# A change to a kernel

A Trainium2 kernel in raw Bass. Each change is traced through the code before it is run; then its result is given, and at the end why.

## The inputs

From the reference program:

~~~python
kernel_name = 'mk_prb_d1_jaxref_r8_866db7'
~~~

The reference program's inputs, by name, type and shape:

~~~text
L0_attn_x: float32 [8, 512, 128]
L0_attn_w_qkv: float32 [128, 3072]
L0_attn_w_out: float32 [1024, 128]
L0_attn_b_out: float32 [128]
L0_attn_logit_scale: float32 [16, 1, 1]
L0_ffn_Wqkv: float32 [6, 128, 3072]
L0_ffn_q_scale: float32 [6, 64]
L0_ffn_k_scale: float32 [6, 64]
L0_ffn_Wo: float32 [6, 1024, 128]
L0_ffn_ln_g: float32 [6, 128]
L0_ffn_ln_b: float32 [6, 128]
L0_ffn_W1: float32 [6, 128, 682]
L0_ffn_b1: float32 [6, 682]
L0_ffn_W2: float32 [6, 341, 128]
L0_ffn_b2: float32 [6, 128]
~~~

## The kernel

This version passes the check below. Parts that the changes do not touch are left out, as marked.

~~~python
from contextlib import ExitStack
import numpy as np
import concourse.bass as bass
from concourse import mybir
P = 128
ALU = mybir.AluOpType
ACT = mybir.ActivationFunctionType
F32 = mybir.dt.float32
I32 = mybir.dt.int32
BF16 = mybir.dt.bfloat16
X = mybir.AxisListType.X
DIM = 128
H, DH = 16, 64
PAIRS = H // 2
INNER = H * DH
WIN = 32
KEYS = 2 * WIN
SEQ = 512
NU = SEQ // P
NW = P // WIN
# ... lines 21 to 24 left out
FH = int(DIM * 4 * 2 / 3)
CH = [P, P, FH - 2 * P]
NC = len(CH)
ONES_ROW = 96
# ... lines 29 to 32 left out
def build(nc, x_in, consts, a_logit, a_bout, a_wqk, a_wv, a_wo, l_wqk, l_wv, l_wo, l_scale, l_w1, l_w2, l_small, out):
    NB = x_in.shape[0]
    L = l_w1.shape[0]
    NBLK = NB * NU
    x_dram = x_in.rearrange("b (k p) d -> p (b k) d", p=P)
    out_dram = out.rearrange("b (k p) d -> b p k d", p=P)
    with ExitStack() as ctx:
        def sb(name, shape, dt=F32):
            return ctx.enter_context(nc.sbuf_tensor(name, shape, dt))
        credits = {}
        def sem(name, credit=0):
            s = ctx.enter_context(nc.semaphore(name))
            credits[name] = (s, credit)
            return s
        def at(name, n):
            return n + credits[name][1]
# ... lines 49 to 51 left out
        xsT = sb("xsT", [P, WIN + SEQ + 1])
        xdup = sb("xdup", [P, NW, 2, KEYS])
        xw = sb("xw", [P, NU, NW, DIM])
        qk = sb("qk", [P, 2 * INNER])
        sq = sb("sq", [P, 2 * INNER])
        t12 = sb("t12", [P, 4 * INNER])
        qn = sb("qn", [P, 2 * INNER])
        qT = sb("qT", [P, PAIRS, P])
        kpad = sb("kpad", [P, H, WIN + SEQ])
        es = sb("es", [P, INNER])
        pn = sb("pn", [P, INNER])
        pT = sb("pT", [P, PAIRS, P])
# ... lines 64 to 67 left out
        mh = sb("mh", [P, H, DIM])
        cst = sb("cst", [P, P + 2 * KEYS])
        tab = sb("tab", [P, 2, NU, 2, DH])
        tabl = sb("tabl", [P, 2, NU, 2, DH])
        qks = sb("qks", [P, 2, DH])
        mask = sb("mask", [P, 2, H // 2, KEYS], BF16)
        identb = sb("identb", [P, P], BF16)
        onesd = sb("onesd", [P, P])
        ss = sb("ss", [P, 2 * H])
        c15 = sb("c15", [P, 2 * H])
        rn = sb("rn", [P, 2 * H])
        rt = sb("rt", [P, 2 * H])
        mx = sb("mx", [P, H])
        den = sb("den", [P, H])
        rden = sb("rden", [P, H])
# ... lines 83 to 99 left out
        w2 = sb("w2", [P, NC, DIM])
# ... lines 101 to 103 left out
        ident = cst[:, 0:P]
        t1 = t12[:, 0:2 * INNER]
        t2 = t12[:, 2 * INNER:4 * INNER]
        kflat = kpad[:].rearrange("p h c -> p (h c)")
        qTA = kflat[:, 0:PAIRS * SEQ].rearrange("p (h c) -> p h c", h=PAIRS)
        kTA = kflat[:, PAIRS * SEQ:2 * PAIRS * SEQ].rearrange("p (h c) -> p h c", h=PAIRS)
        pTA = t12[:].rearrange("p (s k q) -> p s k q", s=2, k=NU)
        eA = es[:].rearrange("p (s k) -> p s k", s=2)
        yA = y[:].rearrange("p h c -> p (h c)")
        xnb = pn[:, 0:SEQ]
        xnn = qT[:].rearrange("p h c -> p (h c)")[:, 0:SEQ]
        qkA, sqA = (qk[:], t1), (sq[:], t2)
        qnA = (qn[:], xw[:].rearrange("p u w d -> p (u w d)"))
        xnT = xsT[:, WIN:WIN + SEQ]
        fin = qk[:, 0:SEQ]
        fT = qk[:, SEQ:2 * SEQ]
        fdg = qk[:, 2 * SEQ:3 * SEQ]
        fd = sq[:, 0:SEQ]
        fsq = sq[:, SEQ:2 * SEQ]
        fxn = sq[:, 2 * SEQ:3 * SEQ]
        fg = t12[:, 0:2 * SEQ].rearrange("p (s c) -> p s c", s=2)
        ps = ctx.enter_context(nc.psum_tensor("ps", [P, 8 * 512], F32))
        def bank(n, w=1):
# ... lines 127 to 132 stand in the diff
        s_wf = sem("s_wf")
        s_wqs = sem("s_wqs")
        s_avg = sem("s_avg")
        s_mask = sem("s_mask")
        s_row = sem("s_row")
# ... lines 138 to 144 left out
        l_gs = sem("l_gs")
        l_rs = sem("l_rs")
# ... lines 147 to 174 left out
        a_ysb = sem("a_ysb")
        a_o = sem("a_o")
        a_b = sem("a_b")
        a_acc = sem("a_acc", 1)
        l_xin = sem("l_xin")
# ... lines 180 to 202 stand in the diff
        l_e = sem("l_e")
        l_den = sem("l_den")
        l_rd = sem("l_rd")
# ... lines 206 to 215 stand in the diff
        f_b = sem("f_b")
        f_bs = sem("f_bs")
        f_in = sem("f_in")
        f_xt = sem("f_xt", 1)
        f_T = sem("f_T")
# ... lines 221 to 229 left out
        f_h = sem("f_h", 2)
        f_o = sem("f_o", 2)
        f_x = sem("f_x", 2)
        s_fin = sem("s_fin")
        s_out = sem("s_out")
# ... lines 235 to 255 stand in the diff
            return ap.rearrange("p (h d) -> p h d", h=n)
        def newton(pool, done, count, root, half, tmp):
            for step in range(RS_POOL):
                to, a, b, op = ((tmp, root, root, ALU.mult), (tmp, tmp, half, ALU.mult),
                                (tmp, c15[:], tmp, ALU.subtract), (root, root, tmp, ALU.mult))[step % 4]
                if step:
                    pool.wait_ge(done, count * RS_POOL + step)
                nc.gpsimd.tensor_tensor(to, a, b, op).then_inc(done, 1)
        def rsqrt(src, dst, tmp, calls, pre, const):
# ... lines 265 to 270 left out
            link(nc.vector.tensor_scalar(src[1], src[0], const, None, pre))
            v = src[1]
            link(nc.vector.tensor_scalar(dst.bitcast(I32), v.bitcast(I32), -0.5, float(0x5F3759DF), ALU.mult, ALU.add))
            for _ in range(3):
                link(nc.vector.scalar_tensor_tensor(out=tmp, in0=dst, scalar=-0.5, in1=dst, op0=ALU.mult, op1=ALU.mult))
                link(nc.vector.tensor_tensor(tmp, tmp, v, ALU.mult))
                link(nc.vector.scalar_tensor_tensor(out=dst, in0=tmp, scalar=1.5, in1=dst, op0=ALU.add, op1=ALU.mult))
        block = ctx.enter_context(nc.Block())
        @block.sync
        def _(sp):
            for s, credit in credits.values():
                if credit:
                    sp.sem_inc(s, credit)
            sp.dma_start(cst[:], consts[:, 0:P + 2 * KEYS]).then_inc(s_ld, 16)
            sp.dma_start(sc[:], a_logit.partition_broadcast(P)).then_inc(s_ld, 16)
            sp.dma_start(boutb[:], a_bout.partition_broadcast(P)).then_inc(s_ld, 16)
            sp.dma_start(tab[:].rearrange("p a b c d -> p (a b c d)"), consts[:, P + 2 * KEYS:]).then_inc(s_ld, 16)
            for b in range(NB):
                sp.dma_start(acc[:, b * SEQ:(b + 1) * SEQ].rearrange("p (k d) -> p k d", k=NU),
                             x_dram[:, b * NU:(b + 1) * NU, :]).then_inc(s_ld, 16)
            def attention_weights(wqk_dram, wv_dram, wo_dram):
                sp.dma_start(wqk[:], wqk_dram).then_inc(s_wa, 16)
                sp.dma_start(wv[:].rearrange("p h d -> p (h d)"), wv_dram).then_inc(s_wa, 16)
                sp.dma_start(wo[:].rearrange("p h d -> p (h d)"), wo_dram).then_inc(s_wa, 16)
# ... lines 295 to 298 left out
            def ffn_weights(l):
                sp.dma_start(w1[:], layer_row(l_w1, l)).then_inc(s_wf, 16)
                sp.dma_start(w2[:].rearrange("p c d -> p (c d)"), layer_row(l_w2, l)).then_inc(s_wf, 16)
                sp.dma_start(sm[:], layer_row(l_small, l)).then_inc(s_wf, 16)
                sp.dma_start(qks[:].rearrange("p a d -> p (a d)"),
                             l_scale[bass.ds(l, 1)].rearrange("a n -> (a n)").partition_broadcast(P)).then_inc(s_wqs, 16)
            attention_weights(a_wqk, a_wv, a_wo)
            ffn_weights(0)
            sp.wait_ge(a_pj, 2 * NBLK)
            sp.wait_ge(s_m, 1)
# ... lines 309 to 315 stand in the diff
            with sp.Fori(0, NB) as b:
                sp.wait_ge(s_fin, b + 1)
                sp.dma_start(out_dram[bass.ds(b, 1)].rearrange("b p k d -> p (b k) d"),
                             x[:, bass.ds(b * SEQ, SEQ)].rearrange("p (k d) -> p k d", k=NU)).then_inc(s_out, 16)
            sp.wait_ge(s_out, 16 * NB)
        @block.gpsimd
        def _(pool):
            nc.gpsimd.memset(onesd[:], 1.0 / DIM).then_inc(s_avg, 1)
            nc.gpsimd.memset(c15[:], 1.5).then_inc(s_avg, 1)
            pool.wait_ge(s_avg, 2)
            with pool.Fori(0, NB) as b:
                pool.wait_ge(a_xn, b + 1)
                nc.gpsimd.tensor_copy(x[:, bass.ds(b * SEQ, SEQ)], xnn).then_inc(a_xcp, 1)
                for u in range(NU):
                    g = b * NU + u
                    pool.wait_ge(a_gs, g + 1)
                    newton(pool, a_rs, g, arn[:, u % 2], ass[:, u % 2], art[:, u % 2])
# ... lines 333 to 359 stand in the diff
        def _(act):
            act.wait_ge(s_ld, 16 * (4 + NB))
            act.activation(identb[:], ident, ACT.Copy).then_inc(s_mask, 1)
            for m in range(2):
                act.activation(mask[:, m], cst[:, P + m * KEYS:P + (m + 1) * KEYS].unsqueeze(1)
                               .to_broadcast([P, H // 2, KEYS]), ACT.Copy).then_inc(s_mask, 1)
# ... lines 366 to 368 left out
            def copy_tokens(b):
                act.wait_ge(a_xt, b + 1)
                act.activation(xnT, ps_x, ACT.Copy).then_inc(a_xtsb, 1)
            def attend(b, more):
                for u in range(NU + 2):
                    if u < NU:
                        g = b * NU + u
                        act.wait_ge(a_qn, at("a_qn", g - 1))
                        for i in range(2):
                            act.wait_ge(a_pj, g * 2 + (i + 1))
                            act.activation(qkA[u % 2][:, i * INNER:(i + 1) * INNER], (pool0, pool1)[i], ACT.Copy).then_inc(a_qk, 1)
                        act.wait_ge(a_qk, at("a_qk", g * 2 + 2))
                        act.activation(sqA[u % 2], qkA[u % 2], ACT.Square).then_inc(a_sq, 1)
                    if u >= 2:
                        g = b * NU + (u - 2)
                        for i in range(2):
                            act.wait_ge(a_t, at("a_t", g * 2 + (i + 1)))
                            act.activation((qTA, kTA)[i][:, :, (u - 2) * P:(u - 1) * P],
                                           (pool2, pool3)[i].rearrange("p (h c) -> p h c", h=PAIRS),
                                           ACT.Copy).then_inc(a_tsb, 1)
                act.wait_ge(a_xn, b + 1)
                act.activation(xnb, xnn, ACT.Copy).then_inc(a_xnb, 1)
                for n in range(TILES + 2 * NU):
# ... lines 392 to 398 left out
                    if 1 <= n <= TILES:
# ... lines 400 to 404 left out
                        act.activation(pTA[:, h % 2, :, qb * P:(qb + 1) * P],
                                       bank(2 + m % 2).rearrange("p (k q) -> p k q", k=NU), ACT.Copy).then_inc(a_ptsb, 1)
                    if n >= 2 * NU and n % NU == 0:
                        h = n // NU - 2
                        act.wait_ge(a_y, b * H + (h + 1))
                        act.activation(yA[:, (h % 2) * SEQ:(h % 2 + 1) * SEQ], bank(4 + h % 2), ACT.Copy).then_inc(a_ysb, 1)
                    if more and n == TILES + 1:
                        copy_tokens(b + 1)
            copy_tokens(0)
            with act.Fori(0, NB - 1) as b:
                attend(b, True)
            attend(NB - 1, False)
# ... lines 417 to 484 stand in the diff
            def ffn_copy(n):
                act.wait_ge(f_xt, at("f_xt", n + 1))
                act.activation(fT[0:DH, :], bank(0)[0:DH, :], ACT.Copy)
                act.activation(fT[DH:P, 1:SEQ], bank(0)[DH:P, 0:SEQ - 1], ACT.Copy).then_inc(f_T, 1)
            def ffn_square(n):
                act.wait_ge(f_d, n + 1)
                act.activation(fsq, fd, ACT.Square).then_inc(f_sq, 1)
# ... lines 492 to 494 left out
                act.activation(fg[0:CH[c], c % 2], bank((5, 7, 5)[c])[0:CH[c], :], ACT.Gelu,
                               bias=b1s[0:CH[c], NC + c:NC + c + 1]).then_inc(f_g, 1)
            act.wait_ge(s_zero, 2)
            act.wait_ge(a_xcp, at("a_xcp", NB))
# ... lines 499 to 506 stand in the diff
                act.activation(fT[DH:P, 0:1], xsT[DH:P, 0:1], ACT.Copy)
                ffn_copy(l * NB)
                act.wait_ge(l_x, at("l_x", (l + 1) * NBLK))
                ffn_in(l * NB + 1, 1)
# ... lines 511 to 524 left out
                with act.Fori(0, NB - 3) as b:
# ... lines 526 to 529 left out
        def _(dve):
            def fold(n):
                dve.wait_ge(s_m, n + 1)
                nc.vector.tensor_copy(mh[:].rearrange("p h d -> p (h d)"), bank(2, 4)).then_inc(s_msb, 1)
            dve.wait_ge(s_ld, 16 * (4 + NB))
            nc.vector.tensor_scalar(sc[:], sc[:], MAX_LOG_SCALE, None, ALU.min).then_inc(s_sc, 1)
            nc.vector.memset(fh[DH:P, :, NC - 1], 0.0).then_inc(s_row, 1)
# ... lines 537 to 556 left out
            def normalize_tokens(b):
                tokens = acc[:, bass.ds(b * SEQ, SEQ)]
                dve.wait_ge(a_xcp, at("a_xcp", b))
                nc.vector.tensor_tensor(heads(xnn, NU), heads(tokens, NU),
                                        mv[:, bass.ds(b * NU, NU), 0:1].to_broadcast([P, NU, DIM]), ALU.subtract).then_inc(a_dev, 1)
                dve.wait_ge(a_dev, b + 1)
                nc.vector.tensor_tensor(heads(xnn, NU), heads(xnn, NU),
                                        rstd[:, bass.ds(b * NU, NU)].unsqueeze(2).to_broadcast([P, NU, DIM]),
                                        ALU.mult).then_inc(a_xn, 1)
            def attend(b, more):
                tokens = acc[:, bass.ds(b * SEQ, SEQ)]
                def norms(u):
                    g = b * NU + u
                    half = ass[:, u % 2]
                    dve.wait_ge(a_sq, g + 1)
                    nc.vector.tensor_reduce(half, heads(sqA[u % 2], 2 * H), X, ALU.add).then_inc(a_ss, 1)
                    dve.wait_ge(a_ss, g + 1)
                    nc.vector.tensor_scalar(half, half, NORM_FLOOR, 0.5, ALU.max, ALU.mult).then_inc(a_fl, 1)
                    dve.wait_ge(a_fl, g + 1)
                    nc.vector.tensor_scalar(arn[:, u % 2].bitcast(I32), half.bitcast(I32), -0.5,
                                            float(0x5F3759DF - (1 << 22)), ALU.mult, ALU.add).then_inc(a_gs, 1)
                def normalize(u):
# ... lines 579 to 581 left out
                    nc.vector.tensor_tensor(heads(qnA[v], 2 * H), heads(qkA[v], 2 * H),
                                            arn[:, v].unsqueeze(2).to_broadcast([P, 2 * H, DH]), ALU.mult).then_inc(a_qn, 1)
# ... lines 584 to 588 left out
                for n in range(TILES + 1):
                    if n < TILES:
                        h, i = n // NU, n % 4
                        dve.wait_ge(a_s, b * TILES + (n + 1))
                        nc.vector.tensor_reduce(amx[:, i:i + 1], bank(sbank[n % 3]), X, ALU.max).then_inc(a_mx, 1)
                        dve.wait_ge(a_mx, b * TILES + (n + 1))
                        nc.vector.tensor_scalar(anm[:, i:i + 1], amx[:, i:i + 1], sc[:, h:h + 1], -1.0,
                                                ALU.mult, ALU.mult).then_inc(a_nm, 1)
                    if n >= 1:
                        m, i = n - 1, (n - 1) % 4
                        dve.wait_ge(a_e, b * TILES + (m + 1))
                        nc.vector.reciprocal(ardn[:, i:i + 1], aden[:, i:i + 1]).then_inc(a_rd, 1)
                        dve.wait_ge(a_rd, b * TILES + (m + 1))
                        nc.vector.tensor_scalar(eA[:, m % 2], eA[:, m % 2], ardn[:, i:i + 1], None, ALU.mult).then_inc(a_p, 1)
# ... lines 603 to 605 left out
                nc.vector.tensor_tensor(tokens_b, tokens_b, boutb[:].unsqueeze(1).to_broadcast([P, NU, DIM]),
                                        ALU.add).then_inc(a_b, 1)
                dve.wait_ge(a_b, b + 1)
                dve.wait_ge(a_o, b + 1)
                nc.vector.tensor_tensor(tokens, tokens, ps_out, ALU.add).then_inc(a_acc, 1)
            normalize_tokens(0)
            with dve.Fori(0, NB - 1) as b:
# ... lines 613 to 615 left out
            def scale_tables(l):
                dve.wait_ge(s_wqs, (l + 1) * 16)
                nc.vector.tensor_tensor(tabl[:, 0].rearrange("p b c d -> p b (c d)"), tab[:, 0].rearrange("p b c d -> p b (c d)"),
                                        qks[:].rearrange("p c d -> p (c d)").unsqueeze(1).to_broadcast([P, NU, 2 * DH]),
                                        ALU.mult)
                for lo, hi in ((0, DH // 2), (DH // 2, 0)):
                    t = nc.vector.tensor_tensor(tabl[:, 1, :, :, lo:lo + DH // 2], tab[:, 1, :, :, lo:lo + DH // 2],
                                                qks[:, :, hi:hi + DH // 2].unsqueeze(1).to_broadcast([P, NU, 2, DH // 2]),
# ... lines 624 to 686 stand in the diff
                dve.wait_ge(f_b, l + 1)
                for half in range(2):
                    c0 = half * NC
                    nc.vector.tensor_tensor(b1s[:, c0:c0 + NC - 1], sm[:, 2 + c0:1 + c0 + NC], bank(1)[:, c0:c0 + NC - 1], ALU.add)
                    last = nc.vector.tensor_tensor(b1s[0:CH[-1], c0 + NC - 1:c0 + NC], sm[0:CH[-1], 1 + c0 + NC:2 + c0 + NC],
                                                   bank(1)[0:CH[-1], c0 + NC - 1:c0 + NC], ALU.add)
                last.then_inc(f_bs, 1)
                dve.wait_ge(f_bs, l + 1)
            def ffn_deviation(n):
                dve.wait_ge(f_mu, n + 1)
                dve.wait_ge(f_xn, at("f_xn", n))
                nc.vector.tensor_tensor(fd, fT, bank(1), ALU.subtract).then_inc(f_d, 1)
            def ffn_rstd(n):
                dve.wait_ge(f_var, n + 1)
                rsqrt((bank(2)[:, 0:NU], ss[:, 0:NU]), rn[:, 0:NU], rt[:, 0:NU], n + FIRST, ALU.add, EPS)
                dve.wait_ge(s_rs, (n + (FIRST + 1)) * RS)
                for k in range(NU):
                    dg = nc.vector.tensor_scalar(fdg[:, k * P:(k + 1) * P], ident, rn[:, k:k + 1], float(DIM),
                                                 ALU.mult, ALU.mult)
                dg.then_inc(f_dg, 1)
            def ffn_norm(n):
                dve.wait_ge(f_bc, n + 1)
                dve.wait_ge(f_u, at("f_u", n * NC))
                nc.vector.tensor_tensor(fxn, fd, bank(3), ALU.mult).then_inc(f_xn, 1)
            def ffn_gate(n, parity, c):
# ... lines 712 to 714 left out
                nc.vector.scalar_tensor_tensor(out=fh[0:CH[c], parity, c], in0=bank((4, 6, 4)[c])[0:CH[c], :],
                                               scalar=b1s[0:CH[c], c:c + 1], in1=fg[0:CH[c], c % 2],
                                               op0=ALU.add, op1=ALU.mult).then_inc(f_h, 1)
            def ffn_add(n, b):
                dve.wait_ge(f_o, at("f_o", n + 1))
                xb = x[:, bass.ds(b * SEQ, SEQ)]
                nc.vector.tensor_tensor(xb, xb, bank(6), ALU.add).then_inc(f_x, 1)
# ... lines 722 to 750 left out
            with dve.Fori(0, NB) as b:
                xb = x[:, bass.ds(b * SEQ, SEQ)]
                nc.vector.tensor_tensor(xb, xb, acc[:, bass.ds(b * SEQ, SEQ)], ALU.add).then_inc(s_fin, 1)
        @block.tensor
        def _(pe):
            def fold(n):
                pe.wait_ge(s_wa, (n + 1) * 48)
                for h in range(H):
                    rows = slice(h % 2 * DH, (h % 2 + 1) * DH)
# ... lines 760 to 763 left out
            def project(src, i, pool):
                for s in range(2):
                    m = nc.tensor.matmul(pool[:, s * 512:(s + 1) * 512], src,
                                         wqk[:, i * INNER + s * 512:i * INNER + (s + 1) * 512], start=True, stop=True)
                return m
            def transposes(i, pool, src):
                for a in range(PAIRS):
                    t = nc.tensor.transpose(pool[:, a * P:(a + 1) * P], src[:, i * INNER + a * P:i * INNER + (a + 1) * P], ident)
                return t
# ... lines 773 to 783 left out
            def attend(b, more):
                pe.wait_ge(a_xtsb, b + 1)
                for u in range(NU + 2):
                    if u < NU:
                        g = b * NU + u
                        pe.wait_ge(a_qk, at("a_qk", g * 2))
                        project(xnT[:, u * P:(u + 1) * P], 0, pool0).then_inc(a_pj, 1)
                        project(xnT[:, u * P:(u + 1) * P], 1, pool1).then_inc(a_pj, 1)
                    if u >= 2:
# ... lines 793 to 795 left out
                        transposes(0, pool2, qnA[u % 2]).then_inc(a_t, 1)
                        transposes(1, pool3, qnA[u % 2]).then_inc(a_t, 1)
                pe.wait_ge(a_tsb, at("a_tsb", (b + 1) * (2 * NU)))
                def scores(n):
                    h, qb = n // NU, n % NU
                    rows = slice(h % 2 * DH, (h % 2 + 1) * DH)
# ... lines 802 to 807 left out
                for n in range(TILES + 2 * NU + 1):
                    if n + 2 < TILES:
                        scores(n + 2)
                    if n < TILES:
# ... lines 812 to 814 left out
                        for k in range(NU):
                            t = nc.tensor.transpose(bank(2 + n % 2)[:, k * P:(k + 1) * P], eA[:, n % 2, k * P:(k + 1) * P], ident)
# ... lines 817 to 830 left out
                    if 0 <= h < H:
                        if k == 0:
                            pe.wait_ge(a_ysb, b * H + (h + 1))
                        m = nc.tensor.matmul(ps_out[:, k * DIM:(k + 1) * DIM], yA[:, h % 2 * SEQ + k * P:h % 2 * SEQ + (k + 1) * P],
                                             mh[:, slot(h)], start=(h == 0 and k == 0), stop=(h == H - 1), skip_group_check=True)
                        if h == H - 1 and k == NU - 1:
                            m.then_inc(a_o, 1)
            transpose_tokens(0)
# ... lines 839 to 933 stand in the diff
                for k in range(NU):
                    t = nc.tensor.transpose(bank(0)[:, k * P:(k + 1) * P], fin[:, k * P:(k + 1) * P], ident)
                t.then_inc(f_xt, 1)
            def ffn_mean(n):
# ... lines 938 to 947 left out
            def ffn_up(n, c):
# ... lines 949 to 954 left out
                for half in range(2):
                    m = nc.tensor.matmul(bank((4, 6, 4)[c] + half)[0:CH[c], :],
                                         w1s[:, half * FH + c * P:half * FH + c * P + CH[c]], fxn, start=True, stop=True)
                m.then_inc(f_u, 1)
            def ffn_down(n, parity, done):
                pe.wait_ge(f_h, at("f_h", done))
                for k in range(NU):
                    for c in range(NC):
                        rows = P if c < NC - 1 else ONES_ROW + 1
                        m = nc.tensor.matmul(bank(6)[:, k * DIM:(k + 1) * DIM], fh[0:rows, parity, c, k * P:(k + 1) * P],
                                             w2[0:rows, c], start=(c == 0), stop=(c == NC - 1))
                m.then_inc(f_o, 1)
# ... lines 967 to 975 stand in the diff
                    for c in range(NC):
                        col = half * NC + c
                        m = nc.tensor.matmul(bank(1)[0:CH[c], col:col + 1],
                                             w1[:, half * FH + c * P:half * FH + c * P + CH[c]], sm[:, 1:2], start=True, stop=True)
# ... lines 980 to 1001 left out
                with pe.Fori(0, NB // 2 - 2) as pair:
# ... lines 1003 to 1009 left out
def constants():
# ... lines 1011 to 1015 left out
    half = np.arange(0, DH, 2, dtype=np.float32)
# ... lines 1017 to 1033 left out
def kernel(**inputs):
# ... lines 1035 to 1047 left out
    for half in range(2):
        for c in range(NC):
            lo = half * FH + c * P
# ... lines 1051 to 1074 left out
~~~

## The check

Each version is built for the chip and then run in the instruction-level simulator with its race detector on. The run must end, and the outputs must be finite and agree with the reference within bounds. A version can fail by a data race, a semaphore race, a deadlock, NaN or inf, wrong values, a read of memory that it has not written, or a refusal by the build. The simulator fills memory that was never written with NaN and refuses most reads of bytes that still belong to an earlier tile.

## Change 1, to the kernel above

~~~diff
--- before.py
+++ after.py
@@ -127,6 +127,7 @@
             return ps[:, 512 * n:512 * (n + w)]
         pool0, pool1, pool2, pool3 = bank(0, 2), bank(2, 2), bank(4, 2), bank(6, 2)
         ps_out, ps_x = bank(6), bank(7)
+        ps_o = ps[:, 0:DIM]
         sbank = (0, 1, 7)
         s_ld = sem("s_ld")
         s_wa = sem("s_wa")
@@ -180,23 +181,22 @@
         l_xt = sem("l_xt", 2)
         l_xsT = sem("l_xsT")
         l_xdup = sem("l_xdup")
-        l_xw = sem("l_xw")
+        l_xw = sem("l_xw", 1)
         l_xwsb = sem("l_xwsb", 1)
         l_pq = sem("l_pq")
-        l_pk = sem("l_pk")
-        l_q = sem("l_q")
-        l_k = sem("l_k")
+        l_pk = sem("l_pk", 3)
         l_sqq = sem("l_sqq", 1)
-        l_sq = sem("l_sq", 1)
+        l_sqk = sem("l_sqk", 1)
         l_ss = sem("l_ss", 1)
-        l_rp = sem("l_rp", 2)
-        l_rot = sem("l_rot")
+        l_rq = sem("l_rq", 1)
+        l_rk = sem("l_rk", 1)
+        l_rotq = sem("l_rotq", 1)
+        l_rotk = sem("l_rotk", 1)
         l_qn = sem("l_qn", 1)
         l_tq = sem("l_tq")
         l_tk = sem("l_tk", 1)
         l_qT = sem("l_qT")
         l_kT = sem("l_kT")
-        l_kT2 = sem("l_kT2")
         l_s = sem("l_s", 1)
         l_mx = sem("l_mx")
         l_sub = sem("l_sub", 2)
@@ -206,10 +206,9 @@
         l_p = sem("l_p", 1)
         l_pt = sem("l_pt", 1)
         l_pT = sem("l_pT")
-        l_y0 = sem("l_y0")
-        l_y1 = sem("l_y1")
-        l_y0sb = sem("l_y0sb", 1)
-        l_y1sb = sem("l_y1sb", 3)
+        l_y = sem("l_y", 4)
+        l_y0sb = sem("l_y0sb", 2)
+        l_y1sb = sem("l_y1sb", 2)
         l_o = sem("l_o", 1)
         l_x = sem("l_x", 1)
         f_w = sem("f_w")
@@ -235,21 +234,23 @@
         def keys(odd, u):
             rows = slice(odd * DH, (odd + 1) * DH)
             return (kpad[rows].rearrange("p (a s) c -> p a s c", s=2)[:, :, odd, WIN + u * P:WIN + (u + 1) * P],
-                    pool1[rows].rearrange("p (h c) -> p h c", h=PAIRS))
+                    pool2[rows].rearrange("p (h c) -> p h c", h=PAIRS))
+        DEPTH = 5
         def layer_blocks(eng, l, turn, after_first=None):
             g0 = l * NBLK
-            for c in (-3, -2, -1):
-                turn(g0, 0, c, False)
-                if c == -3 and after_first:
+            for c in range(-DEPTH, 0):
+                turn(g0, 0, c, NBLK)
+                if c == -DEPTH and after_first:
                     after_first()
-            if NB > 1:
-                with eng.Fori(0, NB - 1) as b:
-                    for c in range(NU):
-                        turn(g0 + b * NU, b * NU, c, False)
-            for c in range(NU):
-                turn(g0 + (NB - 1) * NU, (NB - 1) * NU, c, True)
-        def stages(c, last):
-            return [c + k >= 0 and (not last or c + k < NU) for k in range(4)]
+            whole = NB - 2
+            with eng.Fori(0, whole) as b:
+                for c in range(NU):
+                    turn(g0 + b * NU, b * NU, c, NBLK)
+            for b in range(whole, NB):
+                for c in range(NU):
+                    turn(g0 + b * NU, b * NU, c, (NB - b) * NU)
+        def stages(c, left):
+            return [0 <= c + k < left for k in range(DEPTH + 1)]
         def slot(h):
             return h % 2 * PAIRS + h // 2
         def heads(ap, n):
@@ -309,7 +310,7 @@
             layer_attention_weights(0)
             if L > 1:
                 with sp.Fori(1, L) as l:
-                    sp.wait_ge(l_pk, l * NBLK)
+                    sp.wait_ge(l_pk, at("l_pk", l * NBLK))
                     layer_attention_weights(l)
                     sp.wait_ge(f_x, at("f_x", l * NB))
                     ffn_weights(l)
@@ -333,27 +334,25 @@
             pool.wait_ge(a_acc, at("a_acc", NB))
             nc.gpsimd.memset(xsT[:], 0.0).then_inc(s_zero, 1)
             nc.gpsimd.memset(kpad[:], 0.0).then_inc(s_zero, 1)
-            def turn(g, lb, c, last):
-                has = stages(c, last)
-                if has[2]:
-                    n = c + 2
-                    pool.wait_ge(l_q, g + (n + 1))
-                    pool.wait_ge(l_ss, at("l_ss", g + n))
-                    nc.gpsimd.tensor_tensor(sq[:, 0:INNER], qk[:, 0:INNER], qk[:, 0:INNER], ALU.mult).then_inc(l_sqq, 1)
-                    for i in range(2):
-                        half = slice(i * INNER, (i + 1) * INNER)
-                        pool.wait_ge(l_rp, at("l_rp", (g + n) * 2 + (i + 1)))
-                        rotated = nc.gpsimd.tensor_tensor(t1[:, half], t1[:, half], t2[:, half], ALU.add)
-                    rotated.then_inc(l_rot, 1)
-                    pool.wait_ge(l_rot, g + (n + 1))
-                    pool.wait_ge(l_gs, g + (n + 1))
-                    newton(pool, l_rs, g + n, rn[:], ss[:], rt[:])
+            def turn(g, lb, c, left):
+                has = stages(c, left)
+                if has[3]:
+                    n = c + 3
+                    pool.wait_ge(l_rq, at("l_rq", g + (n + 1)))
+                    nc.gpsimd.tensor_tensor(t1[:, 0:INNER], t1[:, 0:INNER], t2[:, 0:INNER], ALU.add).then_inc(l_rotq, 1)
                 if has[1]:
                     n = c + 1
                     pool.wait_ge(l_rd, g + (n + 1))
                     pool.wait_ge(l_pt, at("l_pt", g + n))
                     nc.gpsimd.tensor_tensor(heads(pn[:], H), heads(es[:], H),
                                             rden[:].unsqueeze(2).to_broadcast([P, H, KEYS]), ALU.mult).then_inc(l_p, 1)
+                if has[3]:
+                    n = c + 3
+                    pool.wait_ge(l_rk, at("l_rk", g + (n + 1)))
+                    nc.gpsimd.tensor_tensor(t1[:, INNER:2 * INNER], t1[:, INNER:2 * INNER], t2[:, INNER:2 * INNER],
+                                            ALU.add).then_inc(l_rotk, 1)
+                    pool.wait_ge(l_gs, g + (n + 1))
+                    newton(pool, l_rs, g + n, rn[:], ss[:], rt[:])
             with pool.Fori(0, L) as l:
                 layer_blocks(pool, l, turn)
         @block.scalar
@@ -417,68 +416,66 @@
             def windows(u):
                 a = xsT[:, u * P:u * P + KEYS]
                 return bass.AP(a.tensor, a.offset, [list(a.ap[0]), [WIN, NW], [1, KEYS]])
-            def copy_y(count, odd, done_y, copied, src):
-                act.wait_ge(done_y, count)
-                act.activation(y[:].rearrange("p (a s) (w q) -> p s w a q", s=2, w=NW)[:, odd],
-                               src.rearrange("p (w a q) -> p w a q", w=NW, a=PAIRS), ACT.Copy).then_inc(copied, 1)
-            def turn(g, lb, c, last):
-                has = stages(c, last)
+            def copy_y(odd, src):
+                return act.activation(y[:].rearrange("p (a s) (w q) -> p s w a q", s=2, w=NW)[:, odd],
+                                      src.rearrange("p (w a q) -> p w a q", w=NW, a=PAIRS), ACT.Copy)
+            def turn(g, lb, c, left):
+                has = stages(c, left)
                 if has[3]:
                     n = c + 3
+                    act.wait_ge(l_pk, at("l_pk", g + (n + 1)))
+                    act.wait_ge(l_ss, at("l_ss", g + n))
+                    act.activation(sq[:, INNER:2 * INNER], pool1, ACT.Square).then_inc(l_sqk, 1)
+                if has[2]:
+                    n = c + 2
+                    act.wait_ge(l_tq, g + (n + 1))
+                    act.wait_ge(l_s, at("l_s", g + n))
+                    act.activation(qT[:].rearrange("p h c -> p (h c)"), pool0, ACT.Copy).then_inc(l_qT, 1)
+                    act.wait_ge(l_tk, at("l_tk", g + (n + 1)))
+                    act.activation(*keys(0, n % NU), ACT.Copy)
+                    act.activation(*keys(1, n % NU), ACT.Copy).then_inc(l_kT, 1)
+                if has[5]:
+                    n = c + 5
                     act.wait_ge(l_xt, at("l_xt", g + (n - 1)))
                     act.activation(xin[:, n % 2], x[:, bass.ds((lb + n) * DIM, DIM)], ACT.Copy).then_inc(l_xin, 1)
-                if has[2]:
-                    n = c + 2
-                    act.wait_ge(l_rp, at("l_rp", (g + n) * 2))
-                    act.wait_ge(l_sqq, at("l_sqq", g + n))
-                    act.wait_ge(l_sq, at("l_sq", g + n))
-                    act.wait_ge(l_pq, g + (n + 1))
-                    act.activation(qk[:, 0:INNER], pool0, ACT.Copy).then_inc(l_q, 1)
-                if has[2]:
-                    n = c + 2
-                    act.wait_ge(l_pk, g + (n + 1))
-                    act.activation(qk[:, INNER:2 * INNER], pool1, ACT.Copy).then_inc(l_k, 1)
                 if has[1]:
                     n = c + 1
-                    act.wait_ge(l_tq, g + (n + 1))
-                    act.activation(qT[:].rearrange("p h c -> p (h c)"), pool0, ACT.Copy).then_inc(l_qT, 1)
-                if has[1]:
-                    n = c + 1
-                    u = n % NU
-                    act.wait_ge(l_tk, at("l_tk", g + (n + 1)))
-                    act.activation(*keys(0, u), ACT.Copy).then_inc(l_kT, 1)
-                if has[0]:
-                    n = c
                     act.wait_ge(l_pt, at("l_pt", g + (n + 1)))
+                    act.wait_ge(l_y, at("l_y", g + n))
                     act.activation(pT[:].rearrange("p h c -> p (h c)"), pool2, ACT.Copy).then_inc(l_pT, 1)
-                if has[2]:
-                    n = c + 2
-                    act.wait_ge(l_xw, g + (n + 1))
+                if has[4]:
+                    n = c + 4
+                    act.wait_ge(l_xw, at("l_xw", g + (n + 1)))
+                    act.wait_ge(l_y, at("l_y", g + (n - 3)))
                     act.activation(xw[:, n % NU].rearrange("p w d -> p (w d)"), ps_x, ACT.Copy).then_inc(l_xwsb, 1)
-                if has[2]:
-                    n = c + 2
-                    act.wait_ge(l_k, g + (n + 1))
-                    act.wait_ge(l_ss, at("l_ss", g + n))
-                    act.activation(sq[:, INNER:2 * INNER], qk[:, INNER:2 * INNER], ACT.Square).then_inc(l_sq, 1)
-                if has[0]:
-                    copy_y(g + (c + 1), 0, l_y0, l_y0sb, pool2)
-                if has[3]:
-                    n = c + 3
+                if has[5]:
+                    n = c + 5
                     u = n % NU
                     act.wait_ge(l_xt, at("l_xt", g + (n + 1)))
+                    act.wait_ge(l_pk, at("l_pk", g + (n - 2)))
                     act.activation(xsT[0:DH, WIN + u * P:WIN + (u + 1) * P], ps_x[0:DH, 0:P], ACT.Copy)
                     act.activation(xsT[DH:P, WIN + 1 + u * P:WIN + 1 + (u + 1) * P], ps_x[DH:P, 0:P],
                                    ACT.Copy).then_inc(l_xsT, 1)
                     act.wait_ge(l_xsT, g + (n + 1))
+                    act.wait_ge(l_xw, at("l_xw", g + n))
                     for twice in range(2):
                         dup = act.activation(xdup[:, :, twice, :], windows(u), ACT.Copy)
                     dup.then_inc(l_xdup, 1)
-                if has[0]:
-                    copy_y(g + (c + 1), 1, l_y1, l_y1sb, pool1)
                 if has[1]:
                     n = c + 1
+                    act.wait_ge(l_y, at("l_y", g + (n + 1)))
+                    act.wait_ge(l_o, at("l_o", g + n))
+                    copy_y(0, pool2).then_inc(l_y0sb, 1)
+                    copy_y(1, pool0).then_inc(l_y1sb, 1)
+                if has[2]:
+                    n = c + 2
                     act.wait_ge(l_sub, at("l_sub", g + (n + 1)))
                     act.activation(es[:], es[:], ACT.Exp, scale=QK_SCALE).then_inc(l_e, 1)
+                if has[4]:
+                    n = c + 4
+                    act.wait_ge(l_pq, g + (n + 1))
+                    act.wait_ge(l_ss, at("l_ss", g + n))
+                    act.activation(sq[:, 0:INNER], pool3, ACT.Square).then_inc(l_sqq, 1)
             def ffn_in(n, b):
                 act.wait_ge(f_xt, at("f_xt", n))
                 act.activation(fin, x[:, bass.ds(b * SEQ, SEQ)], ACT.Copy).then_inc(f_in, 1)
@@ -499,8 +496,6 @@
             with act.Fori(0, L) as l:
                 act.wait_ge(f_x, at("f_x", l * NB))
                 layer_blocks(act, l, turn)
-                act.wait_ge(l_rp, at("l_rp", (l + 1) * NBLK * 2))
-                act.wait_ge(l_sqq, at("l_sqq", (l + 1) * NBLK))
                 act.wait_ge(l_x, at("l_x", l * NBLK + NU))
                 ffn_in(l * NB, 0)
                 act.wait_ge(f_xt, at("f_xt", l * NB + 1))
@@ -624,63 +619,65 @@
                                                 ALU.mult)
                 t.then_inc(s_tab, 1)
                 dve.wait_ge(s_tab, l + 1)
-            def turn(g, lb, c, last):
-                has = stages(c, last)
-                def odd_keys(n):
-                    dve.wait_ge(l_tk, at("l_tk", g + (n + 1)))
-                    nc.vector.tensor_copy(*keys(1, n % NU)).then_inc(l_kT2, 1)
-                if has[1] and not has[2]:
-                    odd_keys(c + 1)
-                if has[2]:
-                    n = c + 2
-                    u = n % NU
-                    for i, copied in enumerate((l_q, l_k)):
-                        if i == 1 and has[1]:
-                            odd_keys(c + 1)
-                        half = slice(i * INNER, (i + 1) * INNER)
-                        q3, t13, t23 = (heads(a[:, half], H) for a in (qk, t1, t2))
-                        dve.wait_ge(copied, g + (n + 1))
-                        if i == 0:
-                            dve.wait_ge(l_qn, at("l_qn", g + n))
-                        nc.vector.tensor_tensor(t13, q3, tabl[:, 0, u, i].unsqueeze(1).to_broadcast([P, H, DH]), ALU.mult)
-                        for lo, hi in ((0, DH // 2), (DH // 2, 0)):
-                            sine = nc.vector.tensor_tensor(
-                                t23[:, :, lo:lo + DH // 2], q3[:, :, hi:hi + DH // 2],
-                                tabl[:, 1, u, i, lo:lo + DH // 2].unsqueeze(1).to_broadcast([P, H, DH // 2]), ALU.mult)
-                        sine.then_inc(l_rp, 1)
+            def rotate(i, n, src, done):
+                u = n % NU
+                half = slice(i * INNER, (i + 1) * INNER)
+                q3, t13, t23 = heads(src, H), heads(t1[:, half], H), heads(t2[:, half], H)
+                nc.vector.tensor_tensor(t13, q3, tabl[:, 0, u, i].unsqueeze(1).to_broadcast([P, H, DH]), ALU.mult)
+                for lo, hi in ((0, DH // 2), (DH // 2, 0)):
+                    sine = nc.vector.tensor_tensor(
+                        t23[:, :, lo:lo + DH // 2], q3[:, :, hi:hi + DH // 2],
+                        tabl[:, 1, u, i, lo:lo + DH // 2].unsqueeze(1).to_broadcast([P, H, DH // 2]), ALU.mult)
+                sine.then_inc(done, 1)
+            def turn(g, lb, c, left):
+                has = stages(c, left)
+                if has[1]:
+                    n = c + 1
+                    dve.wait_ge(l_e, g + (n + 1))
+                    nc.vector.tensor_reduce(den[:], heads(es[:], H), X, ALU.add).then_inc(l_den, 1)
+                    dve.wait_ge(l_den, g + (n + 1))
+                    nc.vector.reciprocal(rden[:], den[:]).then_inc(l_rd, 1)
+                if has[3]:
+                    n = c + 3
+                    dve.wait_ge(l_pk, at("l_pk", g + (n + 1)))
+                    dve.wait_ge(l_qn, at("l_qn", g + n))
+                    dve.wait_ge(l_rotk, at("l_rotk", g + n))
+                    rotate(1, n, pool1, l_rk)
                     dve.wait_ge(l_sqq, at("l_sqq", g + (n + 1)))
-                    dve.wait_ge(l_sq, at("l_sq", g + (n + 1)))
+                    dve.wait_ge(l_sqk, at("l_sqk", g + (n + 1)))
                     nc.vector.tensor_reduce(ss[:], heads(sq[:], 2 * H), X, ALU.add).then_inc(l_ss, 1)
                     dve.wait_ge(l_ss, at("l_ss", g + (n + 1)))
                     nc.vector.tensor_scalar(ss[:], ss[:], NORM_FLOOR, 0.5, ALU.max, ALU.mult).then_inc(l_fl, 1)
                     dve.wait_ge(l_fl, g + (n + 1))
                     nc.vector.tensor_scalar(rn[:].bitcast(I32), ss[:].bitcast(I32), -0.5, float(0x5F3759DF - (1 << 22)),
                                             ALU.mult, ALU.add).then_inc(l_gs, 1)
-                if has[1]:
-                    n = c + 1
-                    dve.wait_ge(l_s, at("l_s", g + (n + 1)))
-                    nc.vector.tensor_reduce(mx[:], heads(pool0, H), X, ALU.max).then_inc(l_mx, 1)
-                    dve.wait_ge(l_mx, g + (n + 1))
-                    dve.wait_ge(l_p, at("l_p", g + n))
-                    nc.vector.tensor_tensor(heads(es[:], H), heads(pool0, H),
-                                            mx[:].unsqueeze(2).to_broadcast([P, H, KEYS]), ALU.subtract).then_inc(l_sub, 1)
-                if has[1]:
-                    n = c + 1
-                    dve.wait_ge(l_e, g + (n + 1))
-                    nc.vector.tensor_reduce(den[:], heads(es[:], H), X, ALU.add).then_inc(l_den, 1)
-                    dve.wait_ge(l_den, g + (n + 1))
-                    nc.vector.reciprocal(rden[:], den[:]).then_inc(l_rd, 1)
                 if has[0]:
                     n = c
                     dve.wait_ge(l_o, at("l_o", g + (n + 1)))
                     xb = x[:, bass.ds((lb + n) * DIM, DIM)]
-                    nc.vector.tensor_tensor(xb, xb, ps_out[:, 0:DIM], ALU.add).then_inc(l_x, 1)
+                    nc.vector.tensor_tensor(xb, xb, ps_o, ALU.add).then_inc(l_x, 1)
                 if has[2]:
                     n = c + 2
+                    dve.wait_ge(l_s, at("l_s", g + (n + 1)))
+                    nc.vector.tensor_reduce(mx[:], heads(pool1, H), X, ALU.max).then_inc(l_mx, 1)
+                    dve.wait_ge(l_mx, g + (n + 1))
+                    dve.wait_ge(l_p, at("l_p", g + n))
+                    nc.vector.tensor_tensor(heads(es[:], H), heads(pool1, H),
+                                            mx[:].unsqueeze(2).to_broadcast([P, H, KEYS]), ALU.subtract).then_inc(l_sub, 1)
+                if has[3]:
+                    n = c + 3
                     dve.wait_ge(l_rs, (g + (n + 1)) * RS_POOL)
+                    dve.wait_ge(l_rotq, at("l_rotq", g + (n + 1)))
+                    dve.wait_ge(l_rotk, at("l_rotk", g + (n + 1)))
                     dve.wait_ge(l_tk, at("l_tk", g + n))
                     nc.vector.tensor_tensor(heads(qn[:], 2 * H), heads(t1, 2 * H),
                                             rn[:].unsqueeze(2).to_broadcast([P, 2 * H, DH]), ALU.mult).then_inc(l_qn, 1)
+                if has[4]:
+                    n = c + 4
+                    dve.wait_ge(l_pq, g + (n + 1))
+                    dve.wait_ge(l_qn, at("l_qn", g + n))
+                    dve.wait_ge(l_rotq, at("l_rotq", g + n))
+                    rotate(0, n, pool3, l_rq)
             def ffn_bias(l):
                 dve.wait_ge(s_wf, (l + 1) * 48)
                 nc.vector.tensor_scalar(w1s[:], w1[:], sm[:, 0:1], None, ALU.mult).then_inc(f_w, 1)
@@ -839,95 +836,96 @@
             with pe.Fori(0, NB - 1) as b:
                 attend(b, True)
             attend(NB - 1, False)
-            def turn(g, lb, c, last):
-                has = stages(c, last)
+            def turn(g, lb, c, left):
+                has = stages(c, left)
+                if has[2]:
+                    n = c + 2
+                    pe.wait_ge(l_qn, at("l_qn", g + (n + 1)))
+                    pe.wait_ge(l_y1sb, at("l_y1sb", g + (n - 1)))
+                    transposes(0, pool0, qn[:]).then_inc(l_tq, 1)
+                    pe.wait_ge(l_y0sb, at("l_y0sb", g + (n - 1)))
+                    transposes(1, pool2, qn[:]).then_inc(l_tk, 1)
+                if has[0]:
+                    n = c
+                    pe.wait_ge(l_y0sb, at("l_y0sb", g + (n + 1)))
+                    pe.wait_ge(l_y1sb, at("l_y1sb", g + (n + 1)))
+                    if has[2]:
+                        pe.wait_ge(l_qT, g + (n + 3))
+                    for odd in range(2):
+                        for h in range(odd, H, 2):
+                            m = nc.tensor.matmul(ps_o, y[:, h], mh[:, slot(h)], start=(h == 0), stop=(h == H - 1))
+                    m.then_inc(l_o, 1)
+                if has[1]:
+                    n = c + 1
+                    pe.wait_ge(l_p, at("l_p", g + (n + 1)))
+                    if has[2]:
+                        pe.wait_ge(l_kT, g + (n + 2))
+                    else:
+                        pe.wait_ge(l_y0sb, at("l_y0sb", g + n))
+                    for a in range(PAIRS):
+                        t = nc.tensor.transpose(pool2[:, a * P:(a + 1) * P], pn[:, a * P:(a + 1) * P], ident)
+                    t.then_inc(l_pt, 1)
+                if has[4]:
+                    n = c + 4
+                    pe.wait_ge(l_xdup, g + (n + 1))
+                    pe.wait_ge(l_rq, at("l_rq", g + n))
+                    pe.wait_ge(l_sqq, at("l_sqq", g + n))
+                    for w in range(NW):
+                        t = nc.tensor.transpose(ps_x[:, w * DIM:(w + 1) * DIM], xdup[:, w].rearrange("p a k -> p (a k)"), ident)
+                    t.then_inc(l_xw, 1)
                 if has[2]:
                     n = c + 2
                     u = n % NU
-                    block_T = xsT[:, WIN + u * P:WIN + (u + 1) * P]
-                    pe.wait_ge(l_xsT, g + (n + 1))
-                    pe.wait_ge(l_sub, at("l_sub", g + (n - 1)))
-                    project(block_T, 0, pool0).then_inc(l_pq, 1)
-                    pe.wait_ge(l_y1sb, at("l_y1sb", g + (n - 2)))
-                    project(block_T, 1, pool1).then_inc(l_pk, 1)
-                if has[1]:
-                    n = c + 1
-                    pe.wait_ge(l_qn, at("l_qn", g + (n + 1)))
-                    if has[2]:
-                        pe.wait_ge(l_q, g + (n + 2))
+                    if has[3]:
+                        pe.wait_ge(l_rk, at("l_rk", g + (n + 2)))
+                        pe.wait_ge(l_sqk, at("l_sqk", g + (n + 2)))
                     else:
                         pe.wait_ge(l_sub, at("l_sub", g + n))
-                    transposes(0, pool0, qn[:]).then_inc(l_tq, 1)
-                if has[1]:
-                    n = c + 1
-                    if has[2]:
-                        pe.wait_ge(l_k, g + (n + 2))
-                    else:
-                        pe.wait_ge(l_y1sb, at("l_y1sb", g + (n - 1)))
-                    transposes(1, pool1, qn[:]).then_inc(l_tk, 1)
-                if has[0]:
-                    n = c
-                    pe.wait_ge(l_p, at("l_p", g + (n + 1)))
-                    pe.wait_ge(l_y0sb, at("l_y0sb", g + n))
-                    for a in range(PAIRS):
-                        t = nc.tensor.transpose(pool2[:, a * P:(a + 1) * P], pn[:, a * P:(a + 1) * P], ident)
-                    t.then_inc(l_pt, 1)
-                if has[2]:
-                    n = c + 2
-                    pe.wait_ge(l_xdup, g + (n + 1))
-                    for w in range(NW):
-                        t = nc.tensor.transpose(ps_x[:, w * DIM:(w + 1) * DIM], xdup[:, w].rearrange("p a k -> p (a k)"), ident)
-                    t.then_inc(l_xw, 1)
-                if has[1]:
-                    n = c + 1
-                    u = n % NU
                     pe.wait_ge(l_qT, g + (n + 1))
                     pe.wait_ge(l_kT, g + (n + 1))
-                    pe.wait_ge(l_kT2, g + (n + 1))
                     for s in range(2):
-                        nc.tensor.matmul(pool0[:, s * 512:(s + 1) * 512], identb[:],
+                        nc.tensor.matmul(pool1[:, s * 512:(s + 1) * 512], identb[:],
                                          mask[:, 0 if u == 0 else 1].rearrange("p h k -> p (h k)"), start=True, stop=False,
                                          skip_group_check=True)
                     for a in range(PAIRS):
                         for w in range(NW):
                             key0 = u * P + w * WIN
-                            m = nc.tensor.matmul(pool0[w * WIN:(w + 1) * WIN, a * 2 * KEYS:(a + 1) * 2 * KEYS],
+                            m = nc.tensor.matmul(pool1[w * WIN:(w + 1) * WIN, a * 2 * KEYS:(a + 1) * 2 * KEYS],
                                                  qT[:, a, w * WIN:(w + 1) * WIN], kpad[:, 2 * a:2 * a + 2, key0:key0 + KEYS],
                                                  start=False, stop=True, skip_group_check=True)
                     m.then_inc(l_s, 1)
-                if has[0]:
-                    n = c
-                    pe.wait_ge(l_pT, g + (n + 1))
-                    pe.wait_ge(l_xwsb, at("l_xwsb", g + (n + 1)))
-                    windows_times(0, n, pool2).then_inc(l_y0, 1)
-                if has[3]:
-                    n = c + 3
+                if has[5]:
+                    n = c + 5
                     pe.wait_ge(l_xin, g + (n + 1))
                     pe.wait_ge(l_xwsb, at("l_xwsb", g + n))
                     nc.tensor.transpose(ps_x[:, 0:P], xin[:, n % 2], ident).then_inc(l_xt, 1)
-                if has[0]:
-                    n = c
-                    if has[1]:
-                        pe.wait_ge(l_kT, g + (n + 2))
-                        pe.wait_ge(l_kT2, g + (n + 2))
+                if has[1]:
+                    n = c + 1
+                    pe.wait_ge(l_pT, g + (n + 1))
+                    pe.wait_ge(l_xwsb, at("l_xwsb", g + (n + 1)))
+                    pe.wait_ge(l_x, at("l_x", g + n))
+                    windows_times(n, (pool2, pool0)).then_inc(l_y, 1)
+                if has[4]:
+                    n = c + 4
+                    u = n % NU
+                    block_T = xsT[:, WIN + u * P:WIN + (u + 1) * P]
+                    pe.wait_ge(l_xsT, g + (n + 1))
+                    pe.wait_ge(l_xwsb, at("l_xwsb", g + (n + 1)))
+                    if has[5]:
+                        pe.wait_ge(l_xsT, g + (n + 2))
+                    project(block_T, 0, pool3).then_inc(l_pq, 1)
+                    if has[2]:
+                        pe.wait_ge(l_sub, at("l_sub", g + (n - 1)))
                     else:
-                        pe.wait_ge(l_y1sb, at("l_y1sb", g + n))
-                    windows_times(1, n, pool1).then_inc(l_y1, 1)
-                if has[0]:
-                    n = c
-                    pe.wait_ge(l_y0sb, at("l_y0sb", g + (n + 1)))
-                    pe.wait_ge(l_x, at("l_x", g + n))
+                        pe.wait_ge(l_rk, at("l_rk", g + n))
+                        pe.wait_ge(l_sqk, at("l_sqk", g + n))
+                    project(block_T, 1, pool1).then_inc(l_pk, 1)
+            def windows_times(n, pools):
+                for w in range(NW):
                     for odd in range(2):
-                        if odd:
-                            pe.wait_ge(l_y1sb, at("l_y1sb", g + (n + 1)))
-                        for h in range(odd, H, 2):
-                            m = nc.tensor.matmul(ps_out[:, 0:DIM], y[:, h], mh[:, slot(h)], start=(h == 0), stop=(h == H - 1))
-                    m.then_inc(l_o, 1)
-            def windows_times(odd, n, pool):
-                rows = slice(odd * KEYS, (odd + 1) * KEYS)
-                for w in range(NW):
-                    m = nc.tensor.matmul(pool[:, w * PAIRS * WIN:(w + 1) * PAIRS * WIN], xw[rows, n % NU, w],
-                                         pT[rows, :, w * WIN:(w + 1) * WIN], start=True, stop=True)
+                        rows = slice(odd * KEYS, (odd + 1) * KEYS)
+                        m = nc.tensor.matmul(pools[odd][:, w * PAIRS * WIN:(w + 1) * PAIRS * WIN], xw[rows, n % NU, w],
+                                             pT[rows, :, w * WIN:(w + 1) * WIN], start=True, stop=True)
                 return m
             def ffn_transpose(n):
                 pe.wait_ge(f_in, n + 1)
@@ -967,9 +965,8 @@
             with pe.Fori(0, L) as l:
                 fold(l + 1)
                 layer_blocks(pe, l, turn, after_first=lambda: pe.wait_ge(s_msb, l + 2))
-                pe.wait_ge(l_sub, at("l_sub", (l + 1) * NBLK))
+                pe.wait_ge(l_x, at("l_x", (l + 1) * NBLK))
                 ffn_transpose(l * NB)
-                pe.wait_ge(l_x, at("l_x", (l + 1) * NBLK))
                 pe.wait_ge(s_wf, (l + 1) * 48)
                 pe.wait_ge(f_w, l + 1)
                 for half in range(2):
~~~

### Trace

1. Hunks in order.
- `ps_o = ps[:, 0:DIM]` (bank 0) is new.
- Semaphores: `l_q`, `l_k`, `l_kT2`, `l_y0`, `l_y1`, `l_rp`, `l_rot`, `l_sq` go. `l_rq`, `l_rk`, `l_rotq`, `l_rotk`, `l_sqk`, `l_y` come, and credits change.
- `keys` reads pool2. `layer_blocks` gets DEPTH 5 and `stages(c, left)`.
- SP waits `at("l_pk", ...)`.
- Pool: two rotation adds, `pn`, Newton; it no longer squares.
- ACT: squares from PSUM, all key copies, both y copies.
- DVE: `rotate` reads pool1 and pool3 directly.
- PE: reordered stages; `l_sub` before `ffn_transpose` becomes `l_x`.

2. Loop bounds. The loop passes `left = NBLK`; its largest local block is (NB-3)*4+3+5 = NBLK-4, so every stage exists. The unrolled b = NB-2 has left 8: c=3, k=5 gives 8, dropped. b = NB-1 has left 4. The prologue c=-5..-1 runs blocks from 0. Each block meets each stage once, and `n % NU` is a Python number. `Fori(0, NB - 3)` elsewhere implies NB is large enough.

3. Credits. Can a wait go below zero? `l_y` at n-3 with n=0 gives -3+4 = 1; `l_pk` at n-2 gives 1; `l_xt` at n-1 gives 1; y0sb/y1sb at n-1 are used with n>=0 and credit 2. `l_sub` at n-1 needs has[2], so n>=2. All stay positive and each count means the named blocks.

4. Pool0, banks 0 and 1, PE turn c. Tq(c+2) waits y1sb count c+1, so windows(c) was copied. O(c) waits qT count c+3, so tq(c+2) was copied before bank 0 is overwritten. Windows(c+1) waits `l_x` count c+1, so DVE has read `ps_o`. At c=-1 there is no O; the scores wait on `l_qT` for block 1 precedes windows(0). At the tail, without has[2], nothing is pending from tq. O's sixteen matmuls run without another group in bank 0, so `start=(h == 0)` clears no one's partial sum.

5. Pool2, banks 4 and 5. Tk(c+2) waits y0sb through c; pt(c+1) waits kT(c+2), or y0sb in the tail; windows waits pT(c+1). The even row half of `windows_times` writes pool2 only and the odd half pool0 only, so two row tiles never share a bank there.

6. Pool1, banks 2 and 3. Scores(c+2) wait rk(c+3) and sqk(c+3), the two readers of project k(c+3). Project k(c+4) waits sub(c+2). At c=-4 the waits are rk and sqk of count 0; at c=-3 they cover block 0, which ACT and DVE handle in that same turn. `fold` fills banks 2 to 5; `after_first` waits `s_msb` after c=-5, where PE only wrote bank 7. That holds.

7. Pool3 with ps_x. Xw(c+4) into bank 7 waits xdup (hence xsT(c+4)), rq(c+3) and sqq(c+3). Xt(c+5) waits xwsb(c+4). Project q(c+4) waits xwsb(c+4) and xsT(c+5), so ps_x is empty. Bank 6 now holds only pool3, freed by the same rq and sqq.

8. Do two engines read one bank together? ACT's `act.activation(sq[:, INNER:2 * INNER], pool1, ACT.Square)` and DVE's `rotate(1, n, pool1, l_rk)` both start from `l_pk`; neither waits on the other. The same holds for pool3 after `l_pq`. The Trainium skill's PSUM page lists ScalarE read against VectorE read in one bank and quadrant as a collision on the chip. The bytes are only read, so no value depends on order; whether the stated check reports two reads is not printed. This stays a risk.

9. SBUF reuse, deeper lookahead.
- xsT: block c+5 overwrites slot of c+1, and its shifted half overwrites the column project(c+2) reads; `at("l_pk", g + (n - 2))` covers blocks through c+2.
- xdup waits xw(c+4). xw slot n%4 replaces block c after `l_y` count c+1. xin waits xt of block n-2.
- kpad and qT wait s(c+1); keys stand behind that on the same ACT queue.
- y waits o(c); pT waits y(c); pn waits pt(c); es waits p(c+1).
- rden(c+1): the p(c) wait sits in the preceding turn's subtract.

10. Norm buffers. `ss` and `rn` for c+3 follow qn(c+2), which waited rs(c+2). Each sq half waits the previous `l_ss`; the reduce waits both squares. t1/t2 halves wait qn and their own rot semaphore. qn(c+3) waits rotq, rotk, rs and tk(c+2). `tabl` is scaled earlier on DVE, closed by `s_tab`.

11. Operands. Rotate has one PSUM input and an SBUF table; the x add likewise has one. Pool touches only SBUF. PSUM reads by ACT at rows 64 keep the start partition of their kpad destination. Shapes match: 1024 columns as 16 by 64.

12. Deadlock, turn c. PE tq needs D's qn(c+2) from turn c-1. O needs A's qT. Pt needs p(c+1), which needs rd from D1 and e from turn c-1. Xw needs xdup(c+4), turn c-1. Scores need rk(c+3), early in DVE's turn, whose sqq came from ACT's last step of turn c-1. Xt needs ACT's xwsb, behind pT, behind pt, already issued. Windows need l_x(c), after O. Project k needs sub(c+2), after scores. ACT's y copy, exp and q square follow those. DVE's qn needs Pool Newton, after rk and gs; its last rotate needs pq. Every edge points earlier; no cycle.

13. Layer end. FFN's `fin` lies in qk, no longer used by the blocks, so the dropped ACT waits lose nothing. `ffn_transpose` writes bank 0 after all `l_x`. The next layer's xin waits `f_x`. Removed names have no printed use; omitted lines cannot be judged.

14. Ordering, slots and values all close. The riskiest new access is the shared PSUM read of step 8; its later overwrite is closed by `pe.wait_ge(l_sqk, at("l_sqk", g + (n + 2)))` with the `l_rk` wait. A pass is expected, with a bank conflict as the leading alternative.

Verdict before the run: it passes the check (chance of passing: 69 in 100).

### Result

The version failed with a data race.

~~~text
PsumBankConflict: PSUM bank conflict (core 0): DVE READ(ps) and the earlier Activation READ(ps) both use PSUM bank 6, partitions 0-31, and nothing orders them: the earlier instruction is Activation instruction #1344 and engine DVE is only synchronized with Activation instructions through #1341.
Prior Instruction I-2239 : ACT Activation wait:S[l_ss]>=R[Activation_tmp_2206] out=[dt.float32@sq_set:[[2048, 128], [1, 1024]]] in=[dt.float32@ps_set+3072:[[4096, 128], [1, 1024]], 0, 1, 0] func=ActivationFunctionType.Square  update:S[l_sqq]++1
Current Instruction I-4290 : DVE TensorTensor wait:S[l_rotq]>=R[DVE_tmp_4285] out=[dt.float32@t12_set:[[4096, 128], [1, 1024]]] in=[dt.float32@ps_set+3072:[[4096, 128], [1, 1024]], dt.float32@tabl_set:[[1024, 128], [0, 16], [1, 64]]] op=AluOpType.mult 
~~~

## Trying a fix

Step 8 named this fault: bank 6 in the message is `pool3`, with I-2239 updating `l_sqq` and I-4290 being `rotate(0, n, pool3, l_rq)`. `pool1` has the same pair. DVE must wait for each square; those semaphores already exist.

~~~diff
--- before.py
+++ after.py
@@ -643,7 +643,7 @@
                     dve.wait_ge(l_qn, at("l_qn", g + n))
                     dve.wait_ge(l_rotk, at("l_rotk", g + n))
+                    dve.wait_ge(l_sqk, at("l_sqk", g + (n + 1)))
                     rotate(1, n, pool1, l_rk)
                     dve.wait_ge(l_sqq, at("l_sqq", g + (n + 1)))
-                    dve.wait_ge(l_sqk, at("l_sqk", g + (n + 1)))
                     nc.vector.tensor_reduce(ss[:], heads(sq[:], 2 * H), X, ALU.add).then_inc(l_ss, 1)
                     dve.wait_ge(l_ss, at("l_ss", g + (n + 1)))
@@ -678,4 +678,5 @@
                     dve.wait_ge(l_qn, at("l_qn", g + n))
                     dve.wait_ge(l_rotq, at("l_rotq", g + n))
+                    dve.wait_ge(l_sqq, at("l_sqq", g + (n + 1)))
                     rotate(0, n, pool3, l_rq)
             def ffn_bias(l):
~~~

Each rotation now starts after ACT's square of the same block, so neither pool is read by two engines together. The new risk is a deadlock. ACT's q square needs `l_pq`, `l_ss` of the block before and the steps ahead of it on ACT; DVE supplies `l_ss`, `l_x` and `l_sub` earlier in that turn. The k square needs only events of the turn before. A fault later in the run, hidden until now, weighs more. Chance of passing: 82 in 100.

The patched version passed the check.

The run confirms that the patched version passes in the simulator; it was not run on a chip. The patch cures the fault: each square is ordered before its rotation, giving up the overlap of the two reads and the chance of the rotation going first. The kept `l_pq` and `l_pk` waits and the `l_sqq` wait before the reduce add no order. The `pool1` hunk was not tested alone, and no other printed place needs mending.

## Why change 1 failed

The deciding rule is in the Trainium skill's PSUM page: two engines on one bank and quadrant must be ordered, reads against reads included. Sharing the producer's semaphore does not order two readers.

In the earlier kernel ACT's copy to `qk` was the only reader of each projection, and `l_q` and `l_k` gated the readers of that copy.

On a chip, overlapping reads raise `PSUM_COLLISION` and mostly return wrong data.

The trace in hindsight. Step 8 had the fault in hand, then turned aside with "The bytes are only read, so no value depends on order; whether the stated check reports two reads is not printed." That treated the case as an ordinary memory race, in which reads are harmless. The PSUM page it cited says that colliding readers mostly get wrong data, so the remark about values is false on a chip. The result files the bank conflict under a data race, which the stated check lists.

Step 14's "Ordering, slots and values all close" is false of the ordering, as step 8 itself shows. No message named the `pool1` pair, but the failing version's lines leave it just as unordered, and the patched version orders it too.

To carry over. When a change drops a PSUM-to-SBUF copy and lets ScalarE and VectorE each read the matmul result, check for a wait between the two readers. Any two engines that touch one PSUM bank and quadrant need an order between them, direct or through other waits, whether they read or write and whichever columns they use.
